# A change to a kernel

A Trainium2 kernel in raw Bass. Each change is traced through the code before it is run; then its result is given, and at the end why.

## The inputs

The reference program's inputs, by name, type and shape:

~~~text
x: float32 [8, 256, 256]
itok_B_6_14: int32 [8]
condB_dt: float32 [8]
L0_cond_ln_g: float32 [256]
L0_cond_ln_b: float32 [256]
L0_cond_subj_emb: float32 [32, 64]
L0_cond_hyp_w1: float32 [64, 128]
L0_cond_hyp_b1: float32 [128]
L0_cond_hyp_w2: float32 [128, 128]
L0_cond_hyp_b2: float32 [128]
L0_cond_sty_w1: float32 [128, 64]
L0_cond_sty_b1: float32 [64]
L0_cond_sty_w2: float32 [64, 512]
L0_cond_sty_b2: float32 [512]
L0_cond_router_w: float32 [256, 8]
L0_cond_exp_w1: float32 [8, 256, 1024]
L0_cond_exp_b1: float32 [8, 1024]
L0_cond_exp_w2: float32 [8, 1024, 256]
L0_cond_exp_b2: float32 [8, 256]
L1_cond_A_grid: float32 [2, 256, 256]
L1_cond_B_grid: float32 [3, 256, 256]
~~~

## The kernel

This version passes the check below. Parts that the changes do not touch are left out, as marked.

~~~python
from contextlib import ExitStack
import numpy as np
import concourse.bass as bass
from concourse import mybir
ALU = mybir.AluOpType
ACT = mybir.ActivationFunctionType
F32 = mybir.dt.float32
F32R = mybir.dt.float32r
BF16 = mybir.dt.bfloat16
F16 = mybir.dt.float16
I32 = mybir.dt.int32
AX_X = mybir.AxisListType.X
P = 128
NB, T, D = 8, 256, 256
N = NB * T
NJ = N // P
KD = D // P
E, FF, TOPK = 8, 1024, 2
S_SUB, SE, SH = 32, 64, 128
FB = FF // P
# ... lines 21 to 28 left out
C_IDENT = 0
C_PART = C_IDENT + P
C_BEFORE = C_PART + 2
C_LATER = C_BEFORE + P
C_SLOT = C_LATER + NJ * E
C_FRONT = C_SLOT + 2 * NS * E
# ... lines 35 to 41 stand in the diff
    return ROWS + s // 3 if s % 3 == 2 else 2 * (2 * (s // 3) + s % 3)
def cols_of_parity(s):
    return sum(width(n) for n in range(s % 2, s + 1, 2))
def stencil(n):
    d1, d2 = np.zeros((n, n)), np.zeros((n, n))
    for i in range(1, n - 1):
        d1[i, i - 1], d1[i, i + 1] = -0.5, 0.5
        d2[i, i - 1], d2[i, i], d2[i, i + 1] = 1, -2, 1
    d1[0, :3] = [-1.5, 2, -0.5]
    d1[-1, -3:] = [0.5, -2, 1.5]
    d2[0, :4] = [2, -5, 4, -1]
    d2[-1, -4:] = [-1, 4, -5, 2]
    return d1, d2
def constants():
    c = np.zeros((P, C_ALL), np.float32)
    p = np.arange(P)
    c[:, C_IDENT:C_IDENT + P] = np.eye(P)
    c[:, C_BEFORE:C_BEFORE + P] = p[:, None] < p[None, :]
    c[:, C_LATER:C_LATER + NJ * E] = np.tile(np.arange(E) > 0, NJ)
    lead = np.array([first_col(s) for s in range(NS)])
    c[:, C_SLOT:C_SLOT + NS * E] = np.repeat(lead // TB, E)
    c[:, C_SLOT + NS * E:C_SLOT + 2 * NS * E] = np.repeat(np.where(lead < ROWS, E, NC - 1 - lead), E)
# ... lines 64 to 69 stand in the diff
        c[:, C_EDGE + 8 * n:C_EDGE + 8 * n + 4] = w * m[0, :4]
        c[:, C_EDGE + 8 * n + 4:C_EDGE + 8 * n + 8] = w * m[-1, -4:]
        c[:, C_EDGE + 8 * n] += own
        c[:, C_EDGE + 8 * n + 7] += own
    return c
SMALL = {}
for _name, _rows, _cols in (("ln_g", P, KD), ("ln_b", P, KD), ("router_w", P, KD * E), ("hyp_b1", SH, 1),
                            ("hyp_b2", SH, 1), ("sty_b1", SH // 2, 1), ("sty_b2", P, 2 * D // P),
                            ("subj_emb", S_SUB, SE), ("hyp_w1", SE, SH), ("hyp_w2", SH, SH),
                            ("sty_w1", SH, SH // 2), ("sty_w2", SH // 2, 2 * D)):
# ... lines 80 to 82 left out
def pack(inputs):
# ... lines 84 to 86 left out
    for name, (rows, cols, at) in SMALL.items():
# ... lines 88 to 90 left out
        elif a.ndim == 1 and cols > 1:
            a = a.reshape(cols, P).T
        out[:rows, at:at + cols] = a.reshape(rows, cols)
    return out
def moe_then_stencil(nc, x, ids, dt, exp_w1, exp_b1, exp_w2, exp_b2, a_grid, b_grid, small, consts, out):
    h_rows = nc.dram_tensor("h_rows", (1 + N, D), F32, kind="Internal").ap()
    y_rows = nc.dram_tensor("y_rows", (TOPK * N, D), F32, kind="Internal").ap()
    ctx = ExitStack()
    with ctx:
        def sb(name, shape, dt_=F32):
            return ctx.enter_context(nc.sbuf_tensor(name, shape, dt_))
        def sem(name):
            return ctx.enter_context(nc.semaphore(name))
        psum = ctx.enter_context(nc.psum_tensor("psum", [P, 8, 512], F32))
        banks = [psum[:, i, :] for i in range(8)]
        x_sb = sb("x_sb", [P, NJ, D])
        cst = sb("cst", [P, C_ALL])
        ident = cst[:, C_IDENT:C_IDENT + P]
# ... lines 109 to 114 left out
        b2_all = sb("b2_all", [P, E, D])
        b1_all = sb("b1_all", [P, E, FB])
        grid = sb("grid", [P, 5, KD, D])
        gr = sb("gr", [P, 3, KD * D])
        dt_b = sb("dt_b", [P, NB])
# ... lines 120 to 122 left out
        with ExitStack() as phase:
            def own(name, shape, dt_=F32):
                return phase.enter_context(nc.sbuf_tensor(name, shape, dt_))
# ... lines 126 to 131 left out
            gathered = own("gathered", [P, 2, TB, D])
            y_sb = own("y_sb", [P, 2, TB, D])
# ... lines 134 to 138 left out
        with ExitStack() as phase:
            def own(name, shape, dt_=F32):
                return phase.enter_context(nc.sbuf_tensor(name, shape, dt_))
# ... lines 142 to 215 left out
        def part(name):
            rows, cols, at = SMALL[name]
            return small_sb[0:rows, at:at + cols]
        rw_sb = part("router_w").rearrange("p (k e) -> p k e", k=KD)
        emb, hw1, hw2, sw1, sw2 = (part(n) for n in ("subj_emb", "hyp_w1", "hyp_w2", "sty_w1", "sty_w2"))
        hb1, hb2, sbi1, sbi2 = (part(n) for n in ("hyp_b1", "hyp_b2", "sty_b1", "sty_b2"))
        ln_gain, ln_offset = part("ln_g"), part("ln_b")
        with ExitStack() as phase:
            def own(name, shape, dt_=F32):
# ... lines 225 to 235 stand in the diff
        sty_in = sem("sty_in")
        exp_in = sem("exp_in")
        grid_in = sem("grid_in")
        chain = sem("chain")
        half_set = sem("half_set")
# ... lines 241 to 276 left out
        src_ok, dst_ok = sem("src_ok"), sem("dst_ok")
        rows_in = [sem(f"rows_in{i}") for i in range(2)]
        y_out = [sem(f"y_out{i}") for i in range(2)]
        y_in = [[sem(f"y{c}_in{g}") for g in range(NB // 2)] for c in range(TOPK)]
# ... lines 281 to 292 stand in the diff
        out_tok = out.rearrange("b (q p) d -> p (b q) d", p=P)
        h_rows_tok = h_rows[1:1 + N, :].rearrange("(j p) d -> p j d", p=P)
        y_rows_tok = y_rows.rearrange("(c j p) d -> c p j d", c=TOPK, p=P)
        w1_of = exp_w1.rearrange("e (k p) f -> p e k f", p=P)
# ... lines 297 to 303 stand in the diff
        FIRST, ROUNDS = 4, 3
        assert NS == FIRST + TURNS * ROUNDS + 1
        def at_slot(k, m):
            return k if m is None else TURNS * m + (k - TURNS)
        def landed(k, m):
            return 16 * (k // 2 + 1) if m is None else 8 * TURNS * m + 16 * (k // 2 + 1) - 8 * TURNS
        def moved(k, m):
            per = 16 * cols_of_parity(TURNS - 1)
            return 16 * cols_of_parity(k) if m is None else per * m + 16 * cols_of_parity(k) - per
        def single(k, m):
            return k // 3 if m is None else TURNS // 3 * m + k // 3 - TURNS // 3
        def column(k, m):
            per = first_col(k + TURNS) - first_col(k)
            return first_col(k) if m is None else per * m + first_col(k) - per
        STYLE = 5
        CHUNK = 8
# ... lines 320 to 325 left out
        def _(sp):
            for i in range(4):
                sp.dma_start(x_sb[:, 4 * i:4 * i + 4, :], x_tok[:, 4 * i:4 * i + 4, :]).then_inc(x_in[i], 16)
                if i == 0:
                    sp.dma_start(small_sb[:, :], small[:, 0:SMALL_ALL]).then_inc(sty_in, 16)
            def load(dst, src, s):
                sp.dma_start(dst, src).then_inc(s, 16)
            load(cst[:, C_FRONT:C_ALL], consts[:, C_FRONT:C_ALL], grid_in)
            load(b1_all[:, :, :], small[:, SMALL_ALL:SMALL_ALL + B1_ALL].rearrange("p (e b) -> p e b", b=FB), exp_in)
            load(b2_all[:, :, :], exp_b2.rearrange("(a e) d -> a e d", a=1).partition_broadcast(P), exp_in)
            load(grid[:, 0:2, :, :], a_grid.rearrange("g (q p) d -> p g q d", p=P), grid_in)
            load(grid[:, 2:5, :, :], b_grid.rearrange("g (q p) d -> p g q d", p=P), grid_in)
            load(dt_b[:, :], dt.rearrange("(a b) -> a b", a=1).partition_broadcast(P), grid_in)
            for b in range(NB):
                sp.wait_ge(*rows_taken(b))
                for j in range(2 * b, 2 * b + 2):
                    sp.dma_start(h_rows_tok[:, j, :].rearrange("p (k n) -> p k n", k=KD),
                                 h_tok[:, j, :].rearrange("p (k n) -> p k n", k=KD)[:, :, 0:P]).then_inc(hrows_out, 16)
            def load_w1(k, m):
                s, par = at_slot(k, m), k % 2
                e = sp.value_load(e_idx[0:1, bass.DynSlice(s, 1)], min_val=0, max_val=E - 1)
                sp.wait_ge(w1_hi, s - 1)
                sp.wait_ge(w1_lo, s - 1)
                sp.dma_start(w1_raw[par].rearrange("p (k f) -> p k f", k=KD),
                             w1_of[:, bass.DynSlice(e, 1), :, :].rearrange("p e k f -> p (e k) f")
                             ).then_inc(w1_in[par], 16)
            def load_w2(k, m):
                s, par = at_slot(k, m), k % 2
                e = sp.value_load(e_idx[0:1, bass.DynSlice(s, 1)], min_val=0, max_val=E - 1)
                sp.wait_ge(w2_hi, s - 1)
                sp.wait_ge(w2_lo, s - 1)
                sp.dma_start(w2_raw[par].rearrange("p (b d) -> p b d", b=FB),
                             w2_of[:, bass.DynSlice(e, 1), :, :].rearrange("p e b d -> p (e b) d")
                             ).then_inc(w2_in[par], 16)
            sp.wait_ge(e_ok, 1)
            sp.wait_ge(back_t, NB)
            first_e = [sp.value_load(e_idx[0:1, s:s + 1], min_val=0, max_val=E - 1) for s in range(2)]
            for s in range(2):
                sp.dma_start(w1_raw[s].rearrange("p (k f) -> p k f", k=KD),
                             w1_of[:, bass.DynSlice(first_e[s], 1), :, :].rearrange("p e k f -> p (e k) f")
                             ).then_inc(w1_in[s], 16)
            sp.wait_ge(rows_in[0], moved(0, None))
            for s in range(2):
                sp.dma_start(w2_raw[s].rearrange("p (b d) -> p b d", b=FB),
# ... lines 370 to 375 left out
            with sp.Fori(1, ROUNDS + 1) as m:
# ... lines 377 to 383 left out
            sp.wait_ge(l2_done, NS)
            for par in range(2):
                sp.wait_ge(y_out[par], 16 * cols_of_parity(NS - 1 - par))
            for i in range(2):
                for c, buf in enumerate((Y1, Y2)):
                    sp.dma_start(buf[0][:, 2 * D * i:2 * D * i + 2 * D].rearrange("p (j d) -> p j d", j=2),
                                 y_rows_tok[c, :, 2 * i:2 * i + 2, :]).then_inc(y_first[c][i], 16)
            for g in range(1, NPAIR):
# ... lines 392 to 406 stand in the diff
            sp.wait_ge(hrows_out, 16 * (NJ + 1))
        @block.scalar
        def _(act):
            def load(dst, src, s):
                act.dma_start(dst, src).then_inc(s, 16)
            load(id_i[:, :], ids.rearrange("(a b) -> a b", a=1).partition_broadcast(S_SUB), sty_in)
            load(cst[:, 0:C_BEFORE], consts[:, 0:C_BEFORE], ident_in)
            load(cst[:, C_BEFORE:C_FRONT], consts[:, C_BEFORE:C_FRONT], cst_in)
            load(h_rows[0:1, :], x[0, 0:1, :], hrows_out)
            act.wait_ge(half_set, 1)
            act.activation(warm[:, :], half[:, :], ACT.Copy)
            def style(i):
                act.wait_ge(sty_pe, i + 1)
                if i == 0:
                    last = act.activation(se_t[:, :], banks[1][0:SE, 0:NB], ACT.Copy)
                elif i == 1:
                    last = act.activation(hy1[:, :], banks[1][:, 8:8 + NB], ACT.Relu, bias=hb1[:, 0:1])
                elif i == 2:
                    last = act.activation(hy2[:, :], banks[1][:, 16:16 + NB], ACT.Identity, bias=hb2[:, 0:1])
                elif i == 3:
                    last = act.activation(sy1[:, :], banks[1][0:SH // 2, 24:24 + NB], ACT.Relu, bias=sbi1[:, 0:1])
                else:
                    for c in range(4):
                        last = act.activation(sty[:, c, :], banks[1][:, 32 + 8 * c:40 + 8 * c], ACT.Identity,
                                              bias=sbi2[:, c:c + 1])
                last.then_inc(sty_act, 1)
            def front(b):
                act.wait_ge(fwd_t, b + 1)
                for k in range(KD):
                    last = act.activation(h_pre[:, k, T * b:T * b + T], banks[4 + b % 2][:, T * k:T * k + T],
                                          ACT.Identity, bias=ln_offset[:, k:k + 1], scale=ln_gain[:, k:k + 1])
                last.then_inc(pre_ok, 1)
            def styled(b):
                act.wait_ge(aff_ok, b + 1)
                for k in range(KD):
                    last = act.activation(hT[:, k, T * b:T * b + T], h_pre[:, k, T * b:T * b + T], ACT.Identity,
                                          bias=aff_b[:, b, k:k + 1], scale=aff_a[:, b, k:k + 1])
# ... lines 444 to 454 left out
            act.activation(gexp[:, :, :], gabs[:, :, :], ACT.Exp, scale=-1.0).then_inc(sty_act, 1)
# ... lines 456 to 469 left out
            def split_w1(k, m, first=False):
# ... lines 471 to 474 left out
                act.activation(w_split[:, 0, par, 0, :], w1_raw[par], ACT.Copy).then_inc(w1_hi, 1)
            def split_w2(k, m):
# ... lines 477 to 480 left out
                act.activation(w_split[:, 1, par, 0, :], w2_raw[par], ACT.Copy).then_inc(w2_hi, 1)
            def split_h(k, m):
# ... lines 483 to 486 left out
                act.activation(slot_h[:, par, 0, :, 0:n],
                               banks[7 if k == 1 else 6].rearrange("p (k n) -> p k n", k=KD)[:, :, 0:n],
                               ACT.Copy).then_inc(h_hi, 1)
            def relus(k, m, bank):
# ... lines 491 to 494 left out
                for i in range(2):
                    blk = 2 * bank + i
                    bias = b1_cur[:, par, blk:blk + 1]
                    if width(k) == 1:
                        last = act.activation(relu[:, bank, i, P:ST], banks[bank][:, ST * i + P:ST * i + ST],
                                              ACT.Identity, bias=bias)
                    else:
                        last = act.activation(relu[:, bank, i, :], banks[bank][:, ST * i:ST * i + ST],
                                              ACT.Relu, bias=bias)
                last.then_inc(part_ok if width(k) == 1 else relu_ok, 1)
            def high(k, m, bank):
# ... lines 506 to 509 left out
                act.activation(hid[:, par, 0, 2 * bank:2 * bank + 2, 0:n], relu[:, bank, :, 0:n],
                               ACT.Relu if width(k) == 1 else ACT.Copy).then_inc(hid_hi, 1)
            def step(k, m, last_slot=False):
                s, par = at_slot(k, m), k % 2
                e = act.value_load(e_idx[0:1, bass.DynSlice(s, 1)], min_val=0, max_val=E - 1)
                act.activation(b1_cur[:, par, :],
                               b1_all[:, bass.DynSlice(e, 1), :].rearrange("p e b -> p (e b)"),
                               ACT.Copy).then_inc(b1_ok, 1)
                if k == 0:
                    split_w2(k, m)
                elif not last_slot:
# ... lines 521 to 547 left out
            def relu_out(g):
                act.wait_ge(t_mm, g + 1)
                if g >= 2:
                    act.wait_ge(out_dma[g % 2], 16 * (g // 2))
                act.activation(OUT[g % 2].rearrange("p (i q d) -> p q i d", i=2, q=2),
                               psum[:, 2 * (g % 2):2 * (g % 2) + 2, :].rearrange("p q (i d) -> p q i d", i=2),
                               ACT.Relu).then_inc(t_relu, 1)
            act.wait_ge(grids_ok, 1)
# ... lines 556 to 565 stand in the diff
                                          bias=ones8[:, 0:1], scale=dt_n[:, 2 * g + i:2 * g + i + 1])
                last.then_inc(t_keep, 1)
            def gated(g):
                for c, y in enumerate((Y1, Y2)):
                    act.wait_ge(y_in[c][g], 16)
                    for j in range(4):
                        yj = y[g][:, D * j:D * j + D]
                        last = act.activation(yj, yj, ACT.Copy, scale=gates[:, c, 4 * g + j:4 * g + j + 1])
                    last.then_inc(t_gated, 1)
# ... lines 575 to 582 stand in the diff
                    elif g == 0:
                        act.wait_ge(t_f, 1)
                    elif g == 1:
# ... lines 586 to 594 stand in the diff
                    keep(g + 1)
                if g < NPAIR - 2:
                    gated(g + 2)
                if g >= 1:
                    relu_out(g - 1)
            for q in range(2):
                act.wait_ge(t_mm, NPAIR + q)
                if q == 0:
                    act.wait_ge(out_dma[(NPAIR - 1) % 2], 16 * ((NPAIR - 1) // 2))
                act.activation(OUT[(NPAIR - 1) % 2].rearrange("p (i q d) -> p q i d", i=2, q=2)[:, q],
                               banks[2 * ((NPAIR - 1) % 2) + q].rearrange("p (i d) -> p i d", i=2),
                               ACT.Relu).then_inc(t_relu, 1)
        @block.gpsimd
        def _(pool):
            pool.memset(half[:, :], -0.5).then_inc(half_set, 1)
            pool.wait_ge(half_set, 1)
            def number(out, pattern, base=0, by_partition=0):
                pool.iota(out, pattern=pattern, base=base, channel_multiplier=by_partition,
                          allow_small_or_imprecise_dtypes=True).then_inc(iota_ok, 1)
            for i in range(NB + 3):
# ... lines 615 to 628 left out
            pool.tensor_tensor(e_cmp[:, :, :, :],
                               cst[0:1, C_SLOT:C_SLOT + 2 * NS * E].rearrange("p (c s e) -> p c s e", c=2, e=E),
                               t_off[0:1, :, :].rearrange("p c (a e) -> p c a e", a=1).broadcast_to([1, 2, NS, E]),
                               ALU.subtract).then_inc(e_link, 1)
# ... lines 633 to 636 left out
            pool.tensor_tensor(e_cmp[:, 0, :, :], e_cmp[:, 0, :, :], e_cmp[:, 1, :, :], ALU.mult).then_inc(e_link, 1)
# ... lines 638 to 673 left out
            def plus(g, c):
# ... lines 675 to 677 left out
                pool.tensor_tensor(field(g), field(g), (Y1, Y2)[c][g], ALU.add).then_inc(t_f_pool, 1)
            def add_y1(g):
                pool.wait_ge(t_gated, 2 * g - 1)
                pool.dma_start(field(g), Y1[g], accum_op=ALU.add).then_inc(y1_added[g], 16)
            def add_y2(g):
                pool.wait_ge(t_gated, 2 * g)
# ... lines 684 to 702 stand in the diff
            center(1)
            add_y2(2)
# ... lines 705 to 714 stand in the diff
                if i == 0:
                    pe.wait_ge(sty_in, 32)
                    pe.wait_ge(sty_dve, 1)
                    last = pe.matmul(banks[1][0:SE, 0:NB], emb[:, :], oh_s[:, :], start=True, stop=True)
                else:
                    pe.wait_ge(sty_act, i)
                if i == 1:
                    last = pe.matmul(banks[1][:, 8:8 + NB], hw1[:, :], se_t[:, :], start=True, stop=True)
                elif i == 2:
                    last = pe.matmul(banks[1][:, 16:16 + NB], hw2[:, :], hy1[:, :], start=True, stop=True)
                elif i == 3:
                    last = pe.matmul(banks[1][0:SH // 2, 24:24 + NB], sw1[:, :], hy2[:, :], start=True, stop=True)
                elif i == 4:
                    for c in range(4):
                        last = pe.matmul(banks[1][:, 32 + 8 * c:40 + 8 * c], sw2[:, P * c:P * c + P], sy1[:, :],
# ... lines 730 to 732 left out
            def forward(b):
# ... lines 734 to 736 left out
                for k in range(KD):
                    for q in range(2):
                        last = pe.transpose(banks[4 + b % 2][:, T * k + P * q:T * k + P * q + P],
                                            z[:, (2 * b + q) % 4, P * k:P * k + P], ident)
                last.then_inc(fwd_t, 1)
            def back(b):
# ... lines 743 to 745 left out
                for q in range(2):
                    for k in range(KD):
                        last = pe.matmul(banks[rows_bank(b) + q][:, P * k:P * k + P + E],
                                         hT[:, k, T * b + P * q:T * b + P * q + P], eye_rw[:, k, :],
                                         start=(k == 0), stop=(k == KD - 1), skip_group_check=True)
# ... lines 751 to 768 left out
            rank = banks[2][:, 0:(NJ + 1) * E]
# ... lines 770 to 775 left out
            for t in range(TOPK * NJ):
                if t % CHUNK == 0:
                    pe.wait_ge(ohrow_ok, t // CHUNK + 1)
                last = pe.matmul(banks[1][:, 128:128 + NC], oh_row[:, :, t], tok[:, :, t],
                                 start=(t == 0), stop=(t == TOPK * NJ - 1))
            last.then_inc(perm_mm, 1)
            def turn(k, m):
# ... lines 783 to 788 left out
                for d in range(KD):
                    for t in range(width(k)):
                        last = pe.transpose(banks[bank][:, ST * d + P * t:ST * d + P * t + P],
                                            gathered[:, par, t, P * d:P * d + P], ident)
                last.then_inc(tr_done, 1)
            PARTS = ((0, 0), (0, 1), (1, 0))
            def layer1(j, m):
# ... lines 796 to 800 left out
                for blk in range(FB):
# ... lines 802 to 807 left out
                    if width(j) == 1:
                        both = banks[bank][:, ST * (blk % 2):ST * (blk % 2) + ST].rearrange("p (h n) -> p h n", h=2)
                        for k in range(KD):
                            at = (k * FB + blk) * P
                            pe.matmul(both, w_split[:, 0, par, 0, at:at + P], slot_h[:, par, :, k, 0:P],
                                      start=(k == 0), stop=False)
                            last = pe.matmul(both[:, 0, :], w_split[:, 0, par, 1, at:at + P], slot_h[:, par, 0, k, 0:P],
                                             start=False, stop=(k == KD - 1))
                    for k in range(KD if width(j) == TB else 0):
                        for w, h in PARTS:
                            at = (k * FB + blk) * P
                            last = pe.matmul(banks[bank][:, ST * (blk % 2):ST * (blk % 2) + rows],
                                             w_split[:, 0, par, w, at:at + P], slot_h[:, par, h, k, 0:rows],
# ... lines 821 to 824 left out
            def layer2(k, m, halves=False):
# ... lines 826 to 831 left out
                for t in range(width(k)):
# ... lines 833 to 837 left out
                    for blk in range(FB):
                        for h, w in PARTS:
                            last = pe.matmul(banks[bank][:, D * t:D * t + D],
                                             hid[:, par, h, blk, P * t:P * t + P],
                                             w_split[:, 1, par, w, D * blk:D * blk + D],
# ... lines 843 to 852 left out
            layer1(0, None)
            for k in range(FIRST):
                step(k, None)
            with pe.Fori(1, ROUNDS + 1) as m:
# ... lines 857 to 896 stand in the diff
            def link(ins):
                steps[0] += 1
                ins.then_inc(chain, 1)
                dve.wait_ge(chain, steps[0])
            def chained(ins):
                steps[0] += 1
                ins.then_inc(chain, 1)
            link(dve.memset(ones8[:, :], 1.0))
            def front(i, tokens=True, channels=True):
# ... lines 906 to 915 left out
                if tokens and 0 <= b < NB:
# ... lines 917 to 919 left out
                    for j in range(2 * b, 2 * b + 2):
                        norm = dve.tensor_scalar(z[:, j % 4, :], x_sb[:, j, :], mv1[:, j, 0:1], rs1[:, j:j + 1],
                                                 ALU.subtract, ALU.mult)
                    norm.then_inc(z_ok, 1)
                if do_aff:
                    dve.wait_ge(rs2_ok, b1)
                    last = dve.tensor_tensor(aff_a[:, b0:b1, :], rs2[:, b0:b1, :],
                                             gam[:, :, b0:b1].rearrange("p k b -> p b k"), ALU.mult)
                if do_chan:
                    dve.wait_ge(pre_ok, chan + 1)
                    for k in range(KD):
                        last = dve.bn_stats(st2[:, chan, k, :], h_pre[:, k, T * chan:T * chan + T])
# ... lines 932 to 937 left out
                if do_aff:
                    last = dve.tensor_tensor(aff_m[:, b0:b1, :], mv2[:, b0:b1, :, 0], aff_a[:, b0:b1, :], ALU.mult)
# ... lines 940 to 943 left out
                if do_tok:
                    dve.tensor_scalar(var1[:, 2 * i:2 * i + 2], mv1[:, 2 * i:2 * i + 2, 1], 1e-5, None,
                                      ALU.add).then_inc(var1_ok, 1)
                if do_chan:
                    dve.tensor_scalar(var2[:, chan, :], mv2[:, chan, :, 1], 1e-8, None, ALU.add).then_inc(var2_ok, 1)
                if do_aff:
                    dve.tensor_tensor(aff_b[:, b0:b1, :], sty[:, KD:2 * KD, b0:b1].rearrange("p k b -> p b k"),
                                      aff_m[:, b0:b1, :], ALU.subtract).then_inc(aff_ok, b1 - b0)
            def rows(b):
                dve.wait_ge(back_t, b + 1)
                at = rows_bank(b)
                link(dve.tensor_copy(h_tok[:, 2 * b:2 * b + 2, 0:KD * P + E], psum[:, at:at + 2, 0:KD * P + E]))
# ... lines 956 to 1000 left out
            dve.tensor_tensor(m_bf[:, 0:NJ, :], oh[:, 0, :, :], oh[:, 1, :, :], ALU.add).then_inc(m_ok, 1)
            dve.tensor_tensor(gap[:, :], mx[:, 1, :], mx[:, 0, :], ALU.subtract).then_inc(gap_ok, 1)
# ... lines 1003 to 1046 left out
            dve.tensor_tensor(tok[:, :, :], oh_col[:, :, :], by_tile(token_of[:, :], NC),
                              ALU.mult).then_inc(tok_ok, 1)
            dve.wait_ge(chain, steps[0])
            dve.tensor_copy(e_idx[:, :], e_sum[:, :]).then_inc(e_ok, 1)
            for n in range(TC // CHUNK):
                at = slice(CHUNK * n, CHUNK * n + CHUNK)
# ... lines 1053 to 1062 left out
            row_read(src_cur[:, :, :].rearrange("p s t -> p (s t)"), slice(0, 2 * TB)).then_inc(src_ok, 2)
# ... lines 1064 to 1071 left out
            def source(k, m):
                s, par, w = at_slot(k, m), k % 2, width(k)
                dve.wait_ge(rows_in[par], moved(k - 2, m))
                at = column(k, m)
                dve.tensor_copy(src_cur[:, par, 0:w], src_i[:, bass.DynSlice(at, w)]).then_inc(src_ok, 1)
            def low_w1(k, m):
                s, par = at_slot(k, m), k % 2
                dve.wait_ge(w1_hi, s + 1)
                dve.tensor_tensor(w_split[:, 0, par, 1, :], w1_raw[par], w_split[:, 0, par, 0, :].bitcast(F32),
                                  ALU.subtract).then_inc(w1_lo, 1)
            def low_w2(k, m):
                s, par = at_slot(k, m), k % 2
                dve.wait_ge(w2_hi, s + 1)
                dve.tensor_tensor(w_split[:, 1, par, 1, :], w2_raw[par], w_split[:, 1, par, 0, :].bitcast(F32),
                                  ALU.subtract).then_inc(w2_lo, 1)
            def low_h(k, m):
                s, par, n = at_slot(k, m), k % 2, P * width(k)
                dve.wait_ge(h_hi, s + 1)
                dve.tensor_tensor(slot_h[:, par, 1, :, 0:n],
                                  banks[7 if k == 1 else 6].rearrange("p (k n) -> p k n", k=KD)[:, :, 0:n],
                                  slot_h[:, par, 0, :, 0:n].bitcast(F32), ALU.subtract).then_inc(h_lo, 1)
            def add_halves(k, m, bank):
                dve.wait_ge(part_ok, BANKS * single(k, m) + bank + 1)
                dve.tensor_tensor(relu[:, bank, :, 0:P], banks[bank].rearrange("p (i n) -> p i n", i=2)[:, :, 0:P],
                                  relu[:, bank, :, P:ST], ALU.add).then_inc(relu_ok, 1)
            def low_hid(k, m, bank):
                s, par, n = at_slot(k, m), k % 2, P * width(k)
                dve.wait_ge(hid_hi, BANKS * s + bank + 1)
                if width(k) == 1:
                    dve.scalar_tensor_tensor(out=hid[:, par, 1, 2 * bank:2 * bank + 2, 0:n], in0=relu[:, bank, :, 0:n],
                                             scalar=0.0, in1=hid[:, par, 0, 2 * bank:2 * bank + 2, 0:n].bitcast(F32),
                                             op0=ALU.max, op1=ALU.subtract).then_inc(hid_lo, 1)
                    return
                dve.tensor_tensor(hid[:, par, 1, 2 * bank:2 * bank + 2, 0:n], relu[:, bank, :, 0:n],
                                  hid[:, par, 0, 2 * bank:2 * bank + 2, 0:n].bitcast(F32),
                                  ALU.subtract).then_inc(hid_lo, 1)
            def finish(k, m, halves=False):
# ... lines 1109 to 1112 left out
                at = column(k, m)
                dve.tensor_copy(dst_cur[:, par, 0:w], dst_i[:, bass.DynSlice(at, w)]).then_inc(dst_ok, 1)
                y = banks[4 + par].rearrange("p (t d) -> p t d", t=TB)
                t0 = 0
                if halves:
                    dve.wait_ge(l2_half, 1)
                    dve.tensor_tensor(y_sb[:, par, 0:1, :], y[:, 0:1, :], b2_all[:, bass.DynSlice(e, 1), :],
                                      ALU.add).then_inc(y_half, 1)
                    y, t0 = banks[5 - par].rearrange("p (t d) -> p t d", t=TB), 1
                dve.wait_ge(l2_done, s + 1)
                dve.tensor_tensor(y_sb[:, par, t0:w, :], y[:, t0:w, :],
                                  b2_all[:, bass.DynSlice(e, 1), :].broadcast_to([P, w - t0, D]),
                                  ALU.add).then_inc(y_ok, 1)
# ... lines 1126 to 1165 left out
            dve.wait_ge(grid_in, 64)
            A0, A1, B0, B1, B2 = (grid[:, n, :, :].rearrange("p q d -> p (q d)") for n in range(5))
            dve.tensor_scalar(dt_n[:, :], dt_b[:, :], -1.0, None, ALU.mult)
            dve.tensor_tensor(gr[:, 0, :], B1, A1, ALU.subtract)
            dve.tensor_tensor(gr[:, 1, :], B1, A1, ALU.add)
            ew = cst[:, C_EDGE:C_EDGE + 24].rearrange("p (n c) -> p n c", n=3)
            for at, cols in ((slice(0, 4), slice(0, 4)), (slice(4, 8), slice(D - 4, D))):
                for n, gi, dst in ((0, 3, edge_w[:, 0, 0:KD, at]), (1, 1, edge_t[:, :, at]),
                                   (2, 4, edge_w[:, 1, 0:KD, at])):
                    last = dve.tensor_tensor(dst, grid[:, gi, :, cols], ew[:, n:n + 1, at].broadcast_to([P, KD, 4]),
                                             ALU.mult)
            link(last)
            link(dve.tensor_tensor(edge_w[:, 0, 0:KD, :], edge_w[:, 0, 0:KD, :], edge_t[:, :, :], ALU.add))
            dve.tensor_copy(edge_w[:, :, KD:2 * KD, :], edge_w[:, :, 0:KD, :])
            dve.tensor_scalar(gr[:, 2, :], B2, 0.5, None, ALU.mult)
            dve.tensor_scalar(gr[:, 0:2, :], gr[:, 0:2, :], 0.5, None, ALU.mult).then_inc(grids_ok, 1)
# ... lines 1182 to 1188 left out
            def edge_cols(v):
                ends = v.rearrange("p r (s c) -> p r s c", c=4)
                return ends[:, :, 0:D // 4:D // 4 - 1, :]
            def add_up():
                for i in range(2):
                    for c, y, dst in ((0, Y1, F0), (1, Y2, FV)):
                        dve.wait_ge(y_first[c][i], 16)
                        for j in range(2 * i, 2 * i + 2):
                            at = slice(D * j, D * j + D)
                            last = dve.scalar_tensor_tensor(
                                out=dst[0][:, at], in0=y[0][:, at], scalar=gates[:, c, j:j + 1],
                                in1=x_sb[:, j, :] if c == 0 else F0[0][:, at], op0=ALU.mult, op1=ALU.add)
# ... lines 1201 to 1203 left out
                        last.then_inc(t_first, 1)
                last.then_inc(t_f, 1)
            def wide(v):
                return v.rearrange("p (i n) -> p i n", i=2)
            def over(v):
# ... lines 1209 to 1263 stand in the diff
    import concourse.bacc as _bacc
    from concourse.bass_utils import run_bass_kernel_spmd as _run
    nc = _bacc.Bacc("TRN2", target_bir_lowering=False, num_devices=1)
    arrays, args = {}, []
    given = {name: np.ascontiguousarray(inputs[name]) for name in _INS}
# ... lines 1269 to 1271 left out
    args.append(nc.dram_tensor("out_0_dram", (NB, T, D), F32, kind="ExternalOutput").ap())
# ... lines 1273 to 1275 left out
~~~

## The check

Each version is built for the chip and then run in the instruction-level simulator with its race detector on. The run must end, and the outputs must be finite and agree with the reference within bounds. A version can fail by a data race, a semaphore race, a deadlock, NaN or inf, wrong values, a read of memory that it has not written, or a refusal by the build. The simulator fills memory that was never written with NaN and refuses most reads of bytes that still belong to an earlier tile. The race detector takes semaphore waits and drains, with what follows from them, as order. Queue order serves between TensorE's matmuls and transposes, except in the row-tile case below; on another engine it does not order a compute instruction's write after an earlier compute instruction's read, whatever the distance. It also counts as data races, when nothing orders them, two engines on one PSUM bank and 32-partition quadrant, reads included; two matmuls from different row tiles of one tiling mode into one bank and quadrant; and two Pool instructions in which different Q7 cores both read or both write the same 16 partitions, the cores being counted from each operand's start partition. A wait on an engine's compute instruction covers its earlier compute instructions. Most reads of SBUF or PSUM bytes last written under another tensor's name are refused, padding included.

## Change 1, to the kernel above

~~~diff
--- before.py
+++ after.py
@@ -35,7 +35,8 @@
 C_D1 = C_FRONT
 C_D2 = C_D1 + KD * T
 C_EDGE = C_D2 + KD * T
-C_ALL = C_EDGE + 24
+C_NEXT = C_EDGE + 24
+C_ALL = C_NEXT + KD * P
 def width(s):
     return 1 if s % 3 == 2 else TB
 def first_col(s):
@@ -64,6 +65,10 @@
     c[:, C_PART] = p
     c[:, C_PART + 1] = p + 1
     d1, d2 = stencil(T)
+    for q in range(KD):
+        row, other = (P - 1, P) if q == 0 else (P, P - 1)
+        for n, m in enumerate((0.5 * d2, d1)):
+            c[2 * q + n, C_NEXT + P * q + row % P] = m[row, other]
     c[:, C_D1:C_D1 + KD * T] = d1.T.reshape(KD, P, T).transpose(1, 0, 2).reshape(P, -1)
     c[:, C_D2:C_D2 + KD * T] = 0.5 * d2.T.reshape(KD, P, T).transpose(1, 0, 2).reshape(P, -1)
     for n, (m, w, own) in enumerate(((d2, 0.5, 1.0), (d1, -1.0, 0.0), (d1, 1.0, 0.0))):
@@ -225,11 +230,13 @@
                 return phase.enter_context(nc.sbuf_tensor(name, shape, dt_))
             Y1, Y2 = ([own(f"{n}_{g}", [P, 4 * D])[:, :] for g in range(NB // 2)] for n in ("t_y1", "t_y2"))
             F0, FV = ([own(f"{n}_0", [P, 4 * D])[:, :]] for n in ("t_f0", "t_f"))
-            GG, GF, PA, PB, CC, U1, U2, PP, PQ, SM, OUT = (
+            GG, GF, PA, PB, CC, U1, U2, PP, OUT = (
                 [own(f"{n}_{par}", [P, 4 * D])[:, :] for par in range(2)]
-                for n in ("t_keep", "t_kept", "t_a0f", "t_b2f", "t_d1b2f",
-                          "t_u1", "t_b0f", "t_pf", "t_qf", "t_cols", "t_out"))
+                for n in ("t_keep", "t_kept", "t_a0f", "t_b2f", "t_d1b2f", "t_u1", "t_b0f", "t_pf", "t_out"))
+            PQ = own("t_qf", [P, 4 * D])[:, :]
+            NEXT = [own(f"t_next_{par}", [P, 2 * D]) for par in range(2)]
             FD = [psum[:, 4 + 2 * par:6 + 2 * par, :].rearrange("p b n -> p (b n)") for par in range(2)]
+            SUM = [psum[:, 2 * par:2 * par + 2, :].rearrange("p q (i d) -> p i q d", i=2) for par in range(2)]
             edge_p = own("edge_p", [P, 2, 2, 4, 2, 4])
         x_in = [sem(f"x_in{i}") for i in range(4)]
         ident_in, cst_in = sem("ident_in"), sem("cst_in")
@@ -281,12 +288,15 @@
         y_first = [[sem(f"y{c}_first{i}") for i in range(2)] for c in range(TOPK)]
         t_first = sem("t_first")
         t_f, t_u2 = sem("t_f"), sem("t_u2")
-        t_u1, t_s, t_gf, t_mm, t_relu = (sem(n) for n in ("t_u1", "t_s", "t_gf", "t_mm", "t_relu"))
+        t_u1, t_s, t_mm, t_relu = (sem(n) for n in ("t_u1", "t_s", "t_mm", "t_relu"))
+        t_open, t_seed = sem("t_open"), sem("t_seed")
+        next_clear, ends_clear = sem("next_clear"), sem("ends_clear")
+        next_in = [sem(f"next_in{par}") for par in range(2)]
         y1_added = {g: sem(f"y1_added{g}") for g in range(2, NB // 2)}
         y2_added = {g: sem(f"y2_added{g}") for g in range(2, NB // 2)}
         t_keep, t_fd, t_gated = sem("t_keep"), sem("t_fd"), sem("t_gated")
         t_f_pool = sem("t_f_pool")
-        t_gf_pool, t_s_pool = sem("t_gf_pool"), sem("t_s_pool")
+        t_gf_pool = sem("t_gf_pool")
         out_dma = [sem(f"out_dma{i}") for i in range(3)]
         grids_ok = sem("grids_ok")
         x_tok = x.rearrange("b (q p) d -> p (b q) d", p=P)
@@ -297,7 +307,7 @@
         w2_of = exp_w2.rearrange("e (b p) d -> p e b d", b=FB)
         block = ctx.enter_context(nc.Block())
         NPAIR = NB // 2
-        MERGED = (1, NPAIR - 1)
+        LAST = NPAIR - 1
         def field(g):
             return FV[0] if g == 0 else x_sb[:, 4 * g:4 * g + 4, :].rearrange("p j d -> p (j d)")
         TURNS = 6
@@ -392,15 +402,29 @@
                 for c, buf in enumerate((Y1, Y2)):
                     sp.dma_start(buf[g].rearrange("p (j d) -> p j d", j=4),
                                  y_rows_tok[c, :, 4 * g:4 * g + 4, :]).then_inc(y_in[c][g], 16)
-            for g in range(NPAIR - 1):
+            def rows_next(g):
+                par = g % 2
+                if g >= 2:
+                    sp.wait_ge(t_mm, g - 1)
+                else:
+                    sp.wait_ge(next_clear, par + 1)
+                for n, (u, ready) in enumerate(((U2, t_u2), (U1, t_u1))):
+                    sp.wait_ge(ready, g + 1)
+                    for q, row in ((0, 0), (1, P - 1)):
+                        sp.dma_start(NEXT[par][2 * q + n:2 * q + n + 1, :].rearrange("p (i d) -> p i d", i=2),
+                                     u[par][row:row + 1, :].rearrange("p (i q d) -> p i q d", i=2, q=KD)[:, :, 1 - q, :]
+                                     ).then_inc(next_in[par], 16)
+            rows_next(0)
+            for g in range(LAST):
+                if g + 1 < LAST:
+                    rows_next(g + 1)
                 sp.wait_ge(t_relu, g + 1)
                 sp.dma_start(out_tok[:, 4 * g:4 * g + 4, :],
                              OUT[g % 2].rearrange("p (j d) -> p j d", j=4)).then_inc(out_dma[g % 2], 16)
-            g = NPAIR - 1
             for q in range(2):
                 sp.wait_ge(t_relu, NPAIR + q)
-                sp.dma_start(out_tok[:, 4 * g + q:4 * g + 4:2, :],
-                             OUT[g % 2].rearrange("p (i q d) -> p q i d", i=2, q=2)[:, q]).then_inc(out_dma[2], 16)
+                sp.dma_start(out_tok[:, 4 * LAST + q:4 * LAST + 4:2, :],
+                             OUT[LAST % 2].rearrange("p (i q d) -> p q i d", i=2, q=2)[:, q]).then_inc(out_dma[2], 16)
             sp.wait_ge(out_dma[0], 16 * (NPAIR // 2))
             sp.wait_ge(out_dma[1], 16 * (NPAIR // 2 - 1))
             sp.wait_ge(out_dma[2], 32)
@@ -556,10 +580,8 @@
             act.wait_ge(l2_done, NS)
             act.wait_ge(y_ok, NS)
             def keep(g):
-                if g == 2:
-                    act.wait_ge(t_gf, 1)
-                elif g > 2:
-                    act.wait_ge(t_gf_pool, g - 2)
+                if g >= 2:
+                    act.wait_ge(t_gf_pool, g - 1)
                 for i in range(2):
                     last = act.activation(GG[g % 2][:, 512 * i:512 * i + 512],
                                           grid[:, 3, :, :].rearrange("p q d -> p (q d)"), ACT.Identity,
@@ -575,8 +597,7 @@
             keep(0)
             for g in range(NPAIR):
                 if g >= 2:
-                    act.wait_ge(t_s, g - 1)
-                    act.wait_ge(t_u2, g - 1)
+                    act.wait_ge(t_u1, g - 1)
                 for i in range(2):
                     if g == 0 and i == 0:
                         act.wait_ge(t_first, 1)
@@ -586,9 +607,8 @@
                         act.wait_ge(t_f_pool, 2)
                     else:
                         act.wait_ge(y2_added[g], 16)
-                    last = act.activation(FD[g % 2][:, 512 * i:512 * i + 512], field(g)[:, 512 * i:512 * i + 512],
-                                          ACT.Copy, scale=dt_b[:, 2 * g + i:2 * g + i + 1])
-                last.then_inc(t_fd, 1)
+                    act.activation(FD[g % 2][:, 512 * i:512 * i + 512], field(g)[:, 512 * i:512 * i + 512],
+                                          ACT.Copy, scale=dt_b[:, 2 * g + i:2 * g + i + 1]).then_inc(t_fd, 1)
                 if g == 0:
                     gated(1)
                 if g < NPAIR - 1:
@@ -684,19 +704,22 @@
                 pool.wait_ge(y1_added[g], 16)
                 pool.dma_start(field(g), Y2[g], accum_op=ALU.add).then_inc(y2_added[g], 16)
             def center(g):
-                if g == 1:
+                if g == 0:
+                    pool.wait_ge(t_f, 1)
+                elif g == 1:
                     pool.wait_ge(t_f_pool, 2)
                 else:
                     pool.wait_ge(y2_added[g], 16)
                 pool.wait_ge(t_keep, g + 1)
-                pool.wait_ge(t_u1, g)
-                if g == 2:
-                    pool.wait_ge(t_mm, 1)
+                if g >= 1:
+                    pool.wait_ge(t_u1, g)
+                if g >= 2:
+                    pool.wait_ge(t_mm, g - 1)
                 pool.tensor_tensor(GF[g % 2], GG[g % 2], field(g), ALU.mult).then_inc(t_gf_pool, 1)
-            def merge(g):
-                pool.wait_ge(t_s, g + 1)
-                pool.wait_ge(t_gf_pool, g)
-                pool.tensor_tensor(SM[g % 2], SM[g % 2], GF[g % 2], ALU.add).then_inc(t_s_pool, 1)
+            for par in range(2):
+                pool.memset(NEXT[par][:, :], 0.0).then_inc(next_clear, 1)
+            pool.memset(PQ.rearrange("p (r d) -> p r d", d=D)[:, :, 0:D:D - 1], 0.0).then_inc(ends_clear, 1)
+            center(0)
             plus(1, 0)
             plus(1, 1)
             add_y1(2)
@@ -705,10 +728,7 @@
             add_y1(3)
             center(2)
             add_y2(3)
-            merge(1)
-            pool.wait_ge(t_s_pool, 1)
             center(3)
-            merge(2)
         @block.tensor
         def _(pe):
             def style(i):
@@ -857,40 +877,56 @@
                 for k in range(FIRST, FIRST + TURNS):
                     step(k, m)
             layer2(NS - 1, None, halves=True)
-            def rows_mm(g, q, w, v, k, start=False, stop=False):
+            pe.wait_ge(grid_in, 64)
+            pe.wait_ge(y_first[0][0], 16)
+            for par in range(2):
+                for q in range(2):
+                    last = pe.matmul(banks[2 * par + q], ident, cst[:, C_D1:C_D1 + KD * T], start=True, stop=False,
+                                     skip_group_check=True)
+                last.then_inc(t_open, 1)
+            def rows_mm(g, q, w, v, k, i=None):
                 v = v.rearrange("p (i q d) -> p q i d", i=2, q=2)
-                return pe.matmul(banks[2 * (g % 2) + q].rearrange("p (i d) -> p i d", i=2), w, v[:, k, :, :],
-                                 start=start, stop=stop)
-            def along_rows(g, col, u, start=False):
+                out = banks[2 * (g % 2) + q].rearrange("p (i d) -> p i d", i=2)
+                if i is not None:
+                    return pe.matmul(out[:, i, :], w, v[:, k, i, :], start=False, stop=False, skip_group_check=True)
+                return pe.matmul(out, w, v[:, k, :, :], start=False, stop=False, skip_group_check=True)
+            def own_rows(g, col, u):
+                for q in range(2):
+                    at = col + T * q + P * q
+                    rows_mm(g, q, cst[:, at:at + P], u[g % 2], q)
+            def all_rows(g, col, u, i=None):
                 for q in range(2):
                     for k in range(2):
                         at = col + T * k + P * q
-                        rows_mm(g, q, cst[:, at:at + P], u[g % 2], k, start=start and k == 0)
-            def columns(g):
-                if MERGED[0] <= g < MERGED[1]:
-                    pe.wait_ge(t_s_pool, g)
-                else:
+                        last = rows_mm(g, q, cst[:, at:at + P], u[g % 2], k, i)
+                    if i == 1:
+                        last.then_inc(t_mm, 1)
+            def next_rows(g):
+                pe.wait_ge(next_in[g % 2], 64 * (g // 2 + 1))
+                for q in range(2):
+                    last = pe.matmul(banks[2 * (g % 2) + q], cst[:, C_NEXT + P * q:C_NEXT + P * q + P],
+                                     NEXT[g % 2][:, :], start=False, stop=False, skip_group_check=True)
+                last.then_inc(t_mm, 1)
+            def added(g, v):
+                for q in range(2):
+                    rows_mm(g, q, ident, v[g % 2], q)
+            for g in range(NPAIR):
+                pe.wait_ge(t_seed, g + 1)
+                if g < LAST:
                     pe.wait_ge(t_s, g + 1)
-                for q in range(2):
-                    last = rows_mm(g, q, ident, SM[g % 2], q, stop=True)
-                    if g == NPAIR - 1 or q == 1:
-                        last.then_inc(t_mm, 1)
-            for g in range(NPAIR):
-                if g >= 2:
-                    pe.wait_ge(t_relu, g - 1)
-                if g in (0, NPAIR - 1):
-                    pe.wait_ge(*((t_gf, 1) if g == 0 else (t_gf_pool, g)))
-                    for q in range(2):
-                        rows_mm(g, q, ident, GF[g % 2], q, start=True)
+                    added(g, PP)
                 pe.wait_ge(t_u2, g + 1)
-                along_rows(g, C_D2, U2, start=(MERGED[0] <= g < MERGED[1]))
-                if g >= 2:
-                    columns(g - 1)
-                pe.wait_ge(t_u1, g + 1)
-                along_rows(g, C_D1, U1)
-                if g == 0:
-                    columns(g)
-            columns(NPAIR - 1)
+                (own_rows if g < LAST else all_rows)(g, C_D2, U2)
+                if g >= 1:
+                    next_rows(g - 1)
+                pe.wait_ge(t_gf_pool, g + 1)
+                added(g, GF)
+                if g < LAST:
+                    pe.wait_ge(t_u1, g + 1)
+                    own_rows(g, C_D1, U1)
+            for i in range(2):
+                pe.wait_ge(t_u1, NPAIR + i)
+                all_rows(LAST, C_D1, U1, i)
         @block.vector
         def _(dve):
             steps = [0]
@@ -1209,55 +1245,59 @@
                 return v.rearrange("p (a n) -> p a n", a=1).broadcast_to([P, 2, 512])
             def rows_of(v):
                 return v.rearrange("p (r d) -> p r d", d=D)
-            def center_first():
-                dve.wait_ge(t_f, 1)
-                dve.wait_ge(t_keep, 1)
-                dve.tensor_tensor(GF[0], GG[0], field(0), ALU.mult).then_inc(t_gf, 1)
+            def across(n):
+                return gr[:, n, :].rearrange("p (a q d) -> p a q d", a=1, q=2).broadcast_to([P, 2, 2, D])
+            def images(v):
+                return v.rearrange("p (i q d) -> p i q d", i=2, q=2)
             def products(g):
                 par = g % 2
                 f, a, b = FD[par], PA[par], PB[par]
+                fv, total = images(f), SUM[par]
+                ends = psum[:, 2 * par:2 * par + 2, :].rearrange("p q (i d) -> p (q i) d", i=2)[:, :, 0:D:D - 1]
                 if g >= 2:
                     dve.wait_ge(t_mm, g - 1)
-                dve.wait_ge(t_fd, g + 1)
-                dve.tensor_tensor(wide(U2[par]), over(B0), wide(f), ALU.mult).then_inc(t_u2, 1)
-                dve.tensor_tensor(wide(b), over(gr[:, 2, :]), wide(f), ALU.mult)
+                    dve.wait_ge(t_relu, g - 1)
+                else:
+                    dve.wait_ge(t_open, par + 1)
+                if g == LAST:
+                    dve.wait_ge(t_fd, 2 * g + 2)
+                    dve.wait_ge(ends_clear, 1)
+                    dve.tensor_tensor(images(PQ)[:, :, :, 1:D - 1], across(1)[:, :, :, 0:D - 2], fv[:, :, :, 0:D - 2],
+                                      ALU.mult)
+                else:
+                    dve.memset(ends, 0.0)
+                    for i in range(2):
+                        at = slice(i, i + 1) if g == 0 else slice(0, 2)
+                        dve.wait_ge(t_fd, i + 1 if g == 0 else 2 * g + 2)
+                        last = dve.tensor_tensor(total[:, at, :, 1:D - 1], across(1)[:, at, :, 0:D - 2],
+                                                 fv[:, at, :, 0:D - 2], ALU.mult)
+                        if g > 0:
+                            break
+                    last.then_inc(t_seed, 1)
                 for kind in range(2):
                     last = dve.tensor_tensor(edge_p[:, par, kind, :, :, :], edge_cols(rows_of(f)),
                                              edge_w[:, kind, :, :].rearrange("p r (s c) -> p r s c", s=2), ALU.mult)
-                link(last)
+                chained(last)
+                dve.tensor_tensor(images(PP[par])[:, :, :, 1:D - 1], across(0)[:, :, :, 2:D], fv[:, :, :, 2:D], ALU.mult)
+                dve.wait_ge(chain, steps[0])
+                last = dve.tensor_reduce(rows_of(PP[par])[:, :, 0:D:D - 1], edge_p[:, par, 0, :, :, :], AX_X, ALU.add)
+                if g < LAST:
+                    last.then_inc(t_s, 1)
+                else:
+                    link(last)
+                    dve.tensor_tensor(total, images(PP[par]), images(PQ), ALU.add).then_inc(t_seed, 1)
+                dve.tensor_tensor(wide(U2[par]), over(B0), wide(f), ALU.mult).then_inc(t_u2, 1)
                 bv, cv = rows_of(b), rows_of(CC[par])
                 dve.tensor_reduce(cv[:, :, 0:D:D - 1], edge_p[:, par, 1, :, :, :], AX_X, ALU.add)
-                dve.tensor_reduce(rows_of(SM[par])[:, :, 0:D:D - 1], edge_p[:, par, 0, :, :, :], AX_X, ALU.add)
-                def first_of_rows():
-                    return dve.tensor_tensor(cv[:, :, 1:D - 1], bv[:, :, 2:D], bv[:, :, 0:D - 2], ALU.subtract)
-                def own_columns():
-                    return dve.tensor_tensor(wide(a), over(A0), wide(f), ALU.mult)
-                def rows_out():
-                    dve.tensor_tensor(U1[par], CC[par], a, ALU.subtract).then_inc(t_u1, 1)
-                def both_columns():
-                    dve.tensor_tensor(wide(PP[par]), over(gr[:, 0, :]), wide(f), ALU.mult)
-                    return dve.tensor_tensor(wide(PQ[par]), over(gr[:, 1, :]), wide(f), ALU.mult)
-                if g == 0:
-                    own_columns()
-                    both_columns()
-                    link(first_of_rows())
-                    rows_out()
-                else:
-                    first_of_rows()
-                    link(own_columns())
-                    rows_out()
-                    link(both_columns())
-            def along_columns(g):
-                par = g % 2
-                pv, qv = rows_of(PP[par]), rows_of(PQ[par])
-                dve.tensor_tensor(rows_of(SM[par])[:, :, 1:D - 1], pv[:, :, 2:D], qv[:, :, 0:D - 2],
-                                  ALU.add).then_inc(t_s, 1)
+                chained(dve.tensor_tensor(wide(b), over(gr[:, 2, :]), wide(f), ALU.mult))
+                dve.tensor_tensor(wide(a), over(A0), wide(f), ALU.mult)
+                dve.wait_ge(chain, steps[0])
+                link(dve.tensor_tensor(cv[:, :, 1:D - 1], bv[:, :, 2:D], bv[:, :, 0:D - 2], ALU.subtract))
+                for at in (slice(0, 1024),) if g < LAST else (slice(0, 512), slice(512, 1024)):
+                    dve.tensor_tensor(U1[par][:, at], CC[par][:, at], a[:, at], ALU.subtract).then_inc(t_u1, 1)
             add_up()
             for g in range(NPAIR):
-                if g == 0:
-                    center_first()
                 products(g)
-                along_columns(g)
 _INS = ['x', 'itok_B_6_14', 'condB_dt', 'L0_cond_exp_w1', 'L0_cond_exp_b1', 'L0_cond_exp_w2', 'L0_cond_exp_b2',
         'L1_cond_A_grid', 'L1_cond_B_grid']
 def kernel(**inputs):
~~~

### Trace

**1. The diff, hunk by hunk.**
- Constants: C_NEXT adds KD*P = 256 columns, and C_ALL grows by 256. Rows 0..3 of those columns get four stencil entries.
- Tiles: SM goes, PQ becomes single, NEXT[2] of [P,512] is new, and SUM views banks 0-3.
- Semaphores: t_gf and t_s_pool go. t_open, t_seed, next_clear, ends_clear and next_in[2] come.
- SP: `rows_next` copies single rows of U2 and U1 into NEXT.
- ACT: keep and FD waits change, and t_fd counts halves.
- Pool: center(0), three memsets, no merge.
- PE: opening matmuls, own_rows, next_rows, added, all_rows.
- DVE: products seeds PSUM directly.

**2. Do the NEXT constants match the copied rows?** For q=0 the entry is m[127,128], at column 127 of block 0, partition n. The copy puts partition 0 of half `1 - q` = 1, which is row 128, into NEXT row n. For q=1 it is m[128,127], column 0, partition 2+n, and the copy takes partition 127 of half 0, row 127. n=0 pairs 0.5*d2 with U2, and n=1 pairs d1 with U1. The stencil's end rows stay inside one half, so `own_rows` (at = col+T*q+P*q) plus these entries gives the full product. The constants come with `cst[:, C_FRONT:C_ALL]`, and PE waits `grid_in, 64`, which is all four loads.

**3. Is the start=False accumulation sound on DVE seeds?** The Trainium skill's PSUM page says DVE writes leave the written bits alone, and a matmul without start adds where they are set. The opening matmul writes all 512 columns and 128 partitions of banks 0..3 with start=True, so every bit is set. DVE waits `t_open, par + 1`, then overwrites columns 0 and 255 with the memset and 1..254 with the product. Later groups never start again, so the bits stay set for g=2 and g=3. No stop is given. The same page permits a synchronised read of a partial sum, and every matmul carries skip_group_check.

**4. Column values.** Before, SM[1:255] = p[2:256] + q[0:254]. Now the seed holds gr1*f over 0:254 and PP holds gr0*f over 2:256, both landing at 1:255. The ends come from the reduce into PP, over a zero seed. In LAST, PQ interior plus Pool's zero ends (`ends_clear`) plus PP give the whole of total, so `added(PP)` is rightly skipped.

**5. Operand rules.** The seed reads gr (SBUF) and FD (PSUM) and writes fp32 PSUM: one PSUM input. Its pattern [P,2,2,254] has three free dims, as has the existing in0 `edge_cols`. Matmuls have 512 or 256 columns in one bank. Pool touches only SBUF.

**6. DVE hazards.** edge_p is chained, PP interior follows, then `dve.wait_ge(chain, steps[0])` precedes the reduce. In LAST, `link(last)` covers PP and PQ before the sum. b is chained and waited before cv reads it. The next link covers a and both parts of CC before U1. Are edge_p, PA, PB and CC overwritten two trips later without a wait? Products(g+1) contains chain waits after those reads, so each rewrite is ordered.

**7. PSUM sharing.** At g=0, i=0 DVE reads bank 4 while ACT may write bank 5; `t_fd` 1 then 2 separates them. For g>=1 the wait is 2g+2. ACT rewrites FD after `t_u1, g - 1`, which follows all FD readers of products(g-2), so the removed t_s and t_u2 waits are covered. Banks 0/1 at g=2: DVE waits t_mm 1 and t_relu 1. At g=3 it waits 2 and 2. PE writes only after t_seed g+1. At the end ACT reads bank 2 on t_mm 4 while PE may write bank 3.

**8. t_mm counts.** next_rows(0), (1), (2) give 1, 2, 3. all_rows(i=1) gives 4 for q=0 and 5 for q=1, with i=0 already issued and completed in order. t_u1 goes 1, 2, 3, 4, 5, and PE waits 4 and 5. ACT waits 4 and 5. These agree.

**9. Buffer reuse.** PP, U1 and U2 of parity 0 are rewritten at g=2 after t_mm 1. next_rows(0) waited for next_in[0] at 64, so both PE's and the four DMAs' reads are over. NEXT[0] is refilled after t_mm 1 as well, hence next_in[0] goes to 128 without overlap between the batches. GF[0] is rewritten in center(2) after t_mm 1, GF[1] in center(3) after t_mm 2. GG: keep(2) waits t_gf_pool 1, keep(3) waits 2.

**10. A cycle?** SP issues rows_next(0) and (1) before waiting t_relu 1. PE g=1 needs next_in[0] (t_u1 1) and then emits t_mm 1. That frees relu_out(0), products(2) and center(2). rows_next(2) needs t_u1 3, from products(2), whose waits are t_mm 1, t_relu 1 and t_fd 6. t_fd 6 needs y2_added[2], issued after center(1), which needs t_u1 1. For g=3, FD needs y2_added[3], after center(2), needing t_u1 2, t_mm 1 and t_keep 3. products(3) needs relu_out(1), which needs next_rows(1) in PE g=2, fed by t_seed 3 and next_in[1]. Every edge points back.

**11. First writes over the expert phase's bytes.** Pool now memsets NEXT and PQ with no printed wait. The third phase puts 32 + 8 + 72 KiB before PQ, so PQ sits at 112-116 KiB and NEXT at 116-120 KiB of the overlay. The expert tiles implied by use are raw 32, split 64, slot_h 8, hid 32, relu 8 KiB, then gathered and y_sb. If all precede gathered, y_sb starts near 148 KiB, clear of the memsets. If hid came after y_sb, NEXT would meet the last scatter's source. Lines 126-131 and 638-673, which give the order and Pool's last waits, are left out. The last scatter needs the final y_ok, after l2_done NS, so PE's reads there are over. This stays a risk, not a finding.

**12. Space.** The third phase shrinks by 8 KiB, but cst grows by 1024 bytes in every phase. Printed or inferable tiles: x_sb 16384, cst 8232, b2 8192, b1 256, grid 10240, gr 6144, dt_b 32, expert tiles about 155648. The sum is about 205130 of about 208 KiB, leaving some 7.5 KiB for small unseen tiles. The full total cannot be formed.

**13. Weighing.** No printed line shows a fault. The riskiest new access is DVE's seed in banks 0-3 under start=False matmuls, closed by `t_open`, `t_seed`, `t_mm` and `t_relu`. The Pool memsets and the space margin remain as unseen risks. The forecast is a pass.

Verdict before the run: it passes the check (chance of passing: 77 in 100).

### Result

The version passed the check. It also gave the right result on a Trainium2 chip.

## Why change 1 passed

A near version failed with a data race:

~~~text
PsumBankConflict: PSUM bank conflict (core 0): Activation READ(psum) and the earlier PE WRITE(psum) both use PSUM bank 2, partitions 0-31, and nothing orders them: the earlier instruction is PE instruction #2175 and engine Activation is only synchronized with PE instructions through #2173.
Prior Instruction I-3070 :  PE Matmult out=[dt.float32@psum_set+1280:[[4096, 128], [1, 256]]] in=[dt.float32@t_u1_1_set+768:[[1024, 128], [1, 256]], dt.float32@cst_set+1010:[[2058, 128], [1, 128]]] start_tensor_calc=False stop_tensor_calc=False tile_size=(128, 128) tile_position=(0, 0) 
[cut]
~~~

From that version to this one:

~~~diff
--- before.py
+++ after.py
@@ -422,9 +422,8 @@
                 sp.dma_start(out_tok[:, 4 * g:4 * g + 4, :],
                              OUT[g % 2].rearrange("p (j d) -> p j d", j=4)).then_inc(out_dma[g % 2], 16)
-            for i in range(2):
-                sp.wait_ge(t_relu, NPAIR + i)
-                sp.dma_start(out_tok[:, 4 * LAST + 2 * i:4 * LAST + 2 * i + 2, :],
-                             OUT[LAST % 2][:, 512 * i:512 * i + 512].rearrange("p (q d) -> p q d", q=2)
-                             ).then_inc(out_dma[2], 16)
+            for q in range(2):
+                sp.wait_ge(t_relu, NPAIR + q)
+                sp.dma_start(out_tok[:, 4 * LAST + q:4 * LAST + 4:2, :],
+                             OUT[LAST % 2].rearrange("p (i q d) -> p q i d", i=2, q=2)[:, q]).then_inc(out_dma[2], 16)
             sp.wait_ge(out_dma[0], 16 * (NPAIR // 2))
             sp.wait_ge(out_dma[1], 16 * (NPAIR // 2 - 1))
@@ -619,10 +618,11 @@
                 if g >= 1:
                     relu_out(g - 1)
-            for i in range(2):
-                act.wait_ge(t_mm, NPAIR + i)
-                if i == 0:
-                    act.wait_ge(out_dma[LAST % 2], 16 * (LAST // 2))
-                act.activation(OUT[LAST % 2][:, 512 * i:512 * i + 512].rearrange("p (q d) -> p q d", q=2),
-                               SUM[LAST % 2][:, i], ACT.Relu).then_inc(t_relu, 1)
+            for q in range(2):
+                act.wait_ge(t_mm, NPAIR + q)
+                if q == 0:
+                    act.wait_ge(out_dma[(NPAIR - 1) % 2], 16 * ((NPAIR - 1) // 2))
+                act.activation(OUT[(NPAIR - 1) % 2].rearrange("p (i q d) -> p q i d", i=2, q=2)[:, q],
+                               banks[2 * ((NPAIR - 1) % 2) + q].rearrange("p (i d) -> p i d", i=2),
+                               ACT.Relu).then_inc(t_relu, 1)
         @block.gpsimd
         def _(pool):
@@ -900,5 +900,6 @@
                         at = col + T * k + P * q
                         last = rows_mm(g, q, cst[:, at:at + P], u[g % 2], k, i)
-                return last
+                    if i == 1:
+                        last.then_inc(t_mm, 1)
             def next_rows(g):
                 pe.wait_ge(next_in[g % 2], 64 * (g // 2 + 1))
@@ -926,5 +927,5 @@
             for i in range(2):
                 pe.wait_ge(t_u1, NPAIR + i)
-                all_rows(LAST, C_D1, U1, i).then_inc(t_mm, 1)
+                all_rows(LAST, C_D1, U1, i)
         @block.vector
         def _(dve):
~~~

The place most easily broken is the end of the last pair. U1 arrives one image at a time (`t_u1` 4, then 5), but each of banks 2 and 3 holds 256 columns of both images.

The near version raised `t_mm` after each image. ACT, on `t_mm` 4, read `SUM[LAST % 2][:, i]` with i = 0: image 0 in both banks. PE then went on with image 1. The message's write starts at 1280 = 2·512 + 256, image 1 of bank 2. Its operand at `t_u1_1_set+768` is image 1, half 1, so PE #2175 is the second matmul of that image; ACT was ordered only through #2173, the last of image 0. The columns are disjoint, yet the bank and quadrant are shared. The rule is in the message and in the Trainium skill's PSUM page, which guards by bank and quadrant, not by address.

Here `if i == 1:` with `last.then_inc(t_mm, 1)` inside the q loop raises `t_mm` to 4 only after bank 2's last write, and to 5 after bank 3's. ACT reads `banks[2 * ((NPAIR - 1) % 2) + q]`, so while it reads bank 2, PE can write only bank 3. SP's output slices follow the same q order.

The trace in hindsight. The forecast was right. Steps 7 and 8 decided it: "At the end ACT reads bank 2 on t_mm 4 while PE may write bank 3", with `t_mm` reaching 4 for q = 0 and 5 for q = 1. That is the split the near version lacked, though step 13 names the DVE seed as the riskiest access. Steps 11 and 12 rested on left-out lines: the tile order, Pool's last waits and the small unseen tiles. The pass settles both for the build and the checker: the tiles fit, and Pool's memsets race with nothing.

To carry over. When a result is evacuated in pieces while TensorE still accumulates, check that each piece is made of whole PSUM banks (or separate quadrants) and that its semaphore follows the last matmul into that bank; disjoint columns of one bank do not help.
